# A change to a kernel

A Trainium2 kernel in Tile for eight cores. Each change is traced through the code before it is run; then its result is given, and at the end why.

## The reference

~~~python
import numpy as np
import jax
import jax.numpy as jnp
def _softmax(x, axis=-1):
    return jax.nn.softmax(x, axis=axis)
def _gelu(x):
    return jax.nn.gelu(x, approximate=True)
def _silu(x):
    return jax.nn.silu(x)
def _sigmoid(x):
    return jax.nn.sigmoid(x)
def _layernorm(x, axis=-1, eps=1e-05):
    m = jnp.mean(x, axis=axis, keepdims=True)
    v = jnp.var(x, axis=axis, keepdims=True)
    return (x - m) / jnp.sqrt(v + eps)
def _scatter_add(tgt, idx, src, axis=0):
    return tgt.at[idx].add(src)
def _segment_sum(src, seg, n):
    return jax.ops.segment_sum(src, seg, n)
kernel_name = 'mk_adj_preln_d1_adj_r2_a31870'
def setup_float32(seed: int=0):
    np.random.seed(seed)
    _w = jnp.asarray
    def _rec_inputs():
        import jax
        import jax.numpy as jnp
        _gk = jax.random.key(0)
        x = -0.001547 + 1.001 * jax.random.normal(jax.random.fold_in(_gk, 1), (1354, 64), jnp.float32)
        _w = (1.0 + jnp.arange(1354, dtype=jnp.float32)) ** (-0.5)
        _w = _w / _w.mean()
        _pij = jnp.clip(0.0118168 * _w[:, None] * _w[None, :], 0.0, 1.0)
        _a = jax.random.uniform(jax.random.fold_in(_gk, 2), (1354, 1354)) < _pij
        _a = jnp.logical_or(_a, jnp.eye(1354, dtype=bool))
        _af = _a.astype(jnp.float32)
        _af = _af * jax.random.uniform(jax.random.fold_in(_gk, 3), (1354, 1354), jnp.float32, 0.05, 1)
        adj = _af
        return (x, adj)
    x, adj = _rec_inputs()
    def _L0_gnn_setup():
        import jax, jax.numpy as jnp
        import numpy as np
        def _laplacian(A):
            d = jnp.sum(A, axis=-1)
            dinv = 1.0 / jnp.sqrt(d)
            return A * dinv[:, None] * dinv[None, :]
        def _poly(A, theta):
            t = jax.nn.sigmoid(theta)
            N = A.shape[-1]
            P = jnp.eye(N, dtype=A.dtype)
            seg = P
            for i in range(theta.shape[0]):
                seg = seg @ A
                P = P + seg * t[i]
            return P
        key = jax.random.key(0)
        k1, k2, k3, k4 = jax.random.split(key, 4)
        N, DIN, DOUT, K_CHEB = (2048, 64, 64, 2)
        return {'x': jax.random.normal(k1, (N, DIN), dtype=jnp.float32), 'A': jax.random.uniform(k2, (N, N), dtype=jnp.float32), 'theta': jax.random.normal(k3, (K_CHEB,), dtype=jnp.float32), 'W': jax.random.normal(k4, (DOUT, DIN), dtype=jnp.float32) / np.float32(np.sqrt(DIN)), 'b': jnp.zeros((DOUT,), dtype=jnp.float32), 'k': 4}
    _L0_gnn_all = _L0_gnn_setup()
    _L0_gnn_in = {k: v for k, v in _L0_gnn_all.items() if k in ('theta', 'W', 'b')}
    del _L0_gnn_all
    return {'x': x, 'adj': adj, 'L0_gnn_theta': _L0_gnn_in['theta'], 'L0_gnn_W': _L0_gnn_in['W'], 'L0_gnn_b': _L0_gnn_in['b']}
def reference_float32(x, adj, L0_gnn_theta, L0_gnn_W, L0_gnn_b):
    import jax
    import jax.numpy as jnp
    def _L0_gnn_ref(x, A, theta, W, b, k):
        import jax, jax.numpy as jnp
        import numpy as np
        def _laplacian(A):
            d = jnp.sum(A, axis=-1)
            dinv = 1.0 / jnp.sqrt(d)
            return A * dinv[:, None] * dinv[None, :]
        def _poly(A, theta):
            t = jax.nn.sigmoid(theta)
            N = A.shape[-1]
            P = jnp.eye(N, dtype=A.dtype)
            seg = P
            for i in range(theta.shape[0]):
                seg = seg @ A
                P = P + seg * t[i]
            return P
        S = _laplacian(A)
        S = _poly(S, theta)
        S = _laplacian(S)
        rank = jnp.argsort(jnp.argsort(-S, axis=-1), axis=-1)
        mask = jnp.where(rank < k, jnp.float32(1.0), jnp.float32(0.0))
        S = S * mask
        x = S @ x
        return x @ W.T + b
    h = jnp.maximum(_layernorm(x, axis=-1), 0.0)
    x = x + _L0_gnn_ref(h, adj, L0_gnn_theta, L0_gnn_W, L0_gnn_b, 4)
    return x
_drawn_inputs = setup_float32
def setup_float32(seed=0):
    import zlib
    import numpy as np
    out = dict(_drawn_inputs(seed))
    spreads = {'L0_gnn_b': (0.0, 0.1)}
    factors = {'L0_gnn_theta': 64.0}
    for name, (base, spread) in spreads.items():
        noise = np.random.default_rng([zlib.crc32(name.encode()), seed]).standard_normal(out[name].shape)
        drawn = base * np.exp(spread * noise) if base else spread * noise
        out[name] = jnp.asarray(drawn.astype(out[name].dtype))
    for name, factor in factors.items():
        out[name] = (out[name] * factor).astype(out[name].dtype)
    return out
def setup_inputs():
    return {k: jnp.asarray(v).astype(jnp.bfloat16) for k, v in setup_float32(0).items()}
def reference(**inputs):
    out = reference_float32(**{k: v.astype(jnp.float32) for k, v in inputs.items()})
    return jax.tree.map(lambda v: v.astype(jnp.bfloat16), out)
~~~

## The kernel

This version passes the check below.

~~~python
import numpy as np
import ml_dtypes
import concourse.bass as bass
from concourse import mybir
F32 = mybir.dt.float32
BF = mybir.dt.bfloat16
AL = mybir.AluOpType
AF = mybir.ActivationFunctionType
AX = mybir.AxisListType
N = 1354
NT = 11
B2 = 1018
KP = [128] * 8 + [112] * 3
BC = [512, 512, 330]
ZO = [0, 512, 768, 1024, 1226]
ZW = [512, 256, 256, 202, 128]
NEG = -(1.0 - 2.0 ** -22)
SWD = [256, 256, 224]
def input_shard_spec():
    return {}
def kernel(tc, ins, outs):
    nc = tc.nc
    x, A, theta, W, b = (ins[k] for k in ("x", "adj", "L0_gnn_theta", "L0_gnn_W", "L0_gnn_b"))
    out = outs[0]
    bf = ml_dtypes.bfloat16
    e2 = np.zeros((42, 98 + 336), np.float32)
    for i in range(42):
        e2[i, 98 + 112 * (i // 14) + i % 14] = 1.0
    e2_tab = nc.inline_tensor(e2.astype(bf), name="e2_tab")
    with tc.sbuf_pool(name="sb", bufs=1) as sb, tc.psum_pool(name="ps", bufs=1) as ps, tc.manual_schedule():
        def T(shape, dt, name):
            return sb.tile(shape, dt, name=name)
        def bank(name, tag, dt=F32):
            return ps.tile([128, 512 if dt == F32 else 1024], dt, name=name, tag=tag)
        Ac1 = T([128, N], BF, "Ac1")
        T2f = T([128, N], BF, "T2f")
        At = [T([128, NT, BC[i]], BF, f"At{i}") for i in range(3)]
        IB = T([128, 128], BF, "IB")
        E2 = T([106, 224], BF, "E2")
        SW = T([106, 106], F32, "SW")
        th = T([128, 2], BF, "th")
        t = T([128, 2], F32, "t")
        bb = T([128, 64], BF, "bb")
        Wn = T([64, 64], BF, "Wn")
        xo = T([128, 2, 64], BF, "xo")
        zl = T([128, 128], BF, "zl")
        on = T([128, 128], BF, "on")
        zr = T([128, 512], BF, "zr")
        KD = T([128, NT], F32, "KD")
        V2 = T([128, NT], BF, "V2")
        Q2 = T([128, 3, 2], BF, "Q2")
        QA = T([128, 8, 2], BF, "QA")
        qb2 = T([106, 736], F32, "qb2")
        g = T([128, NT, 64], BF, "g")
        YG1 = T([128, 8, 64], BF, "YG1")
        YG2 = T([112, 3, 64], BF, "YG2")
        own_d = T([128, 2], F32, "own_d")
        d1h = T([128, 3], F32, "d1h")
        eps = T([128, 1], F32, "eps")
        d2s = T([106, 1], F32, "d2s")
        dum = T([128, 1], F32, "dum")
        ee = T([128, 2], F32, "ee")
        nth = T([128, 2], F32, "nth")
        jnk = T([128, N], BF, "jnk")
        jnk2 = T([42, N], BF, "jnk2")
        qb = T([128, N], F32, "qb")
        Z1 = T([128, N + 32], F32, "Z1")
        Z2 = T([106, 736], F32, "Z2")
        def own1(src, c0, c1, i):
            return src[0:1024, c0:c1].rearrange("(p c) d -> p c d", c=8)[:, bass.ds(i, 1), :].rearrange(
                "p c d -> p (c d)")
        def own2(src, c0, c1, i):
            v = src[B2:N, c0:c1].rearrange("(t c p) d -> t c p d", t=3, c=8)
            return v[:, bass.ds(i, 1), :, :].rearrange("t c p d -> t (c p) d")
        def ktile(ap, s):
            if s < 8:
                return ap[:, 0:1024].rearrange("p (a c) -> p c a", c=8)[:, s, :]
            return ap[:, B2 + 112 * (s - 8):B2 + 112 * (s - 7)]
        hist = []
        def dma(depth, out_, in_, eng=None):
            i = (eng or nc.sync).dma_start(out=out_, in_=in_)
            if depth and len(hist) >= depth:
                tc.add_manual_dep(i.ins, hist[-depth].ins.name, mybir.DependencyInfo(
                    mybir.DependencyClass.Sync, mybir.DependencyReason.DATA), reason="pace loads")
            hist.append(i)
        def after(op):
            tc.add_manual_dep(hist[-1].ins, op.ins.name, mybir.DependencyInfo(
                mybir.DependencyClass.Sync, mybir.DependencyReason.DATA), reason="pace loads")
        def load(depth, s0, s1, i, eng=None):
            p = KP[s0]
            c0, c1 = 512 * i, 512 * i + BC[i]
            if s0 < 8:
                src = A[0:1024, c0:c1].rearrange("(a c) d -> a c d", c=8)[:, s0:s1, :]
            else:
                r = B2 + 112 * (s0 - 8)
                src = A[r:r + 112 * (s1 - s0), c0:c1].rearrange("(s a) d -> a s d", a=112)
            dma(depth, At[i][0:p, s0:s1, :], src, eng)
        nc.vector.memset(IB[:], 0.0)
        nc.vector.memset(zr[:], 0.0)
        nc.vector.memset(dum[:], 1.0)
        nc.vector.memset(ee[:], float(np.e))
        nc.vector.memset(KD[:, 8:NT], 1.0)
        nc.vector.memset(eps[:], 1e-5)
        nc.vector.memset(d2s[:], 0.0)
        nc.vector.memset(own_d[:], 1.0)
        nc.gpsimd.memset(zl[:], 0.0)
        nc.gpsimd.dma_start(out=th[:], in_=theta[:].unsqueeze(0).broadcast_to([128, 2]))
        nc.gpsimd.affine_select(out=IB[:], in_=IB[:], compare_op=AL.not_equal, fill=1.0, base=0,
                                pattern=[[-1, 128]], channel_multiplier=1)
        nc.vector.memset(Z2[:], 0.0)
        nc.vector.memset(qb2[:], 0.0)
        nc.vector.memset(SW[:], 0.0)
        nc.vector.memset(E2[:], 0.0)
        pidv = nc.vector.partition_id()
        for arm in tc.SwitchCoreId([mybir.EngineType.SP, mybir.EngineType.Pool], n=512):
            me = arm.logical % 8
            nc.gpsimd.dma_start(out=xo[:, 0, :], in_=own1(x, 0, 64, me))
            nc.gpsimd.dma_start(out=xo[0:42, 1, :], in_=own2(x, 0, 64, me))
            nc.sync.dma_start(out=Ac1[:, 0:1024], in_=own1(A, 0, 1024, me))
            nc.sync.dma_start(out=T2f[0:42, :], in_=own2(A, 0, N, me))
            nc.sync.dma_start(out=Ac1[:, 1024:N], in_=own1(A, 1024, N, me))
            for s in range(4):
                load(0, s, s + 1, 0)
            nc.sync.dma_start(out=T2f[64:106, 0:N - 4], in_=own2(A, 4, N, me))
            hist.clear()
        with tc.collective(replica_groups=[list(range(8))], sems=7,
                           shared_outs=[KD[:], V2[:], Q2[:], QA[:], g[:], YG1[:], YG2[:]]) as cc:
            sem = cc.sems
            def gather(i, o1, o2, K1, K2, K):
                i1 = cc.remote_dma_broadcast_einops(K1, o1, remote_sem=sem[i], repeat="R p f -> S p R f")
                i2 = cc.remote_dma_broadcast_einops(K2, o2, remote_sem=sem[i],
                                                    repeat="R (t p) f -> S (R p) t f", sizes={"p": 14})
                cc.wait_inc(sem[i], i1 + i2, acquire=[K[:]])
            nc.gpsimd.tensor_scalar(out=nth[:], in0=th[:], scalar1=-1.0, scalar2=88.0, op0=AL.mult, op1=AL.min)
            nc.gpsimd.tensor_tensor(out=nth[:], in0=ee[:], in1=nth[:], op=AL.pow)
            U1 = [bank(f"U1_{i}", f"u1_{i}") for i in range(2)] + [None, bank("U1_2", "u1_2")]
            U2 = [bank(f"U2_{i}", f"u2_{i}") for i in range(3)]
            for u, w in ((U1[0], 512), (U2[0], 256), (U1[1], 512), (U2[1], 256), (U2[2], 256), (U1[3], 512)):
                nc.tensor.matmul(u[:, 0:w], zl[:], zr[:, 0:w], start=True, stop=True, skip_group_check=True)
            def warm(n, w=512, i=3):
                for _ in range(n):
                    nc.tensor.matmul(U1[i][:, 0:w], zl[:], zr[:, 0:w], start=True, stop=True, skip_group_check=True)
            warm(1, 256)
            nc.scalar.activation(dum[:], dum[:], AF.Abs_reciprocal_sqrt)
            AT = T([128, NT, 170], BF, "AT")
            pA = bank("pA0", "A", BF)
            pB = bank("pB0", "B", BF)
            def rowsum(j, src, acc):
                return nc.vector.tensor_scalar(out=j, in0=src, scalar1=1.0, scalar2=0.0, op0=AL.mult, op1=AL.add,
                                        accum_out=acc)
            stt = T([128, 2, 6], F32, "stt")
            mv = T([128, 2, 2], F32, "mv")
            rs = T([128, 2], F32, "rs")
            hh = T([128, 2, 64], BF, "hh")
            hT = T([128, 256], BF, "hT")
            WT = T([128, 64], BF, "WT")
            go = T([128, 2, 64], BF, "go")
            xb = T([128, 2, 64], F32, "xb")
            PO = [128, 42]
            rdo = T([128, 2], F32, "rdo")
            sd = T([128, 2], F32, "sd")
            al = T([128, 2], F32, "al")
            ga = T([128, 2], F32, "ga")
            nc.scalar.activation(jnk[:, 0:448], Ac1[:, 0:448], AF.Identity, accum_out=d1h[:, 2:3])
            rowsum(jnk[:, 448:1024], Ac1[:, 448:1024], d1h[:, 0:1])
            r2 = nc.scalar.activation(jnk[:, 1024:N], Ac1[:, 1024:N], AF.Identity, accum_out=d1h[:, 1:2])
            rowsum(jnk2[:], T2f[0:42, :], own_d[0:42, 1:2])
            nc.vector.scalar_tensor_tensor(out=own_d[:, 0:1], in0=d1h[:, 0:1], scalar=d1h[:, 2:3], in1=d1h[:, 1:2],
                                           op0=AL.add, op1=AL.add)
            gather(0, own_d[:, 0:1], own_d[0:42, 1:2], KD[:, 0:8].unsqueeze(2), KD[0:112, 8:NT].unsqueeze(2), KD)
            for s in range(8):
                nc.tensor.transpose(pA[:, s * 128:(s + 1) * 128], ktile(Ac1[:], s), IB[:])
            pC = bank("pC0", "u1_2", BF)
            for s in range(8, NT):
                tc_ = nc.tensor.transpose(pC[0:112, (s - 8) * 128:(s - 7) * 128], ktile(Ac1[:], s), IB[:])
                gate = tc_ if s == 8 else gate
            for s in range(NT):
                nc.tensor.transpose(pB[0:KP[s], s * 42:(s + 1) * 42], ktile(T2f[0:42, :], s), IB[0:42, 0:42])
            load(0, 4, 5, 0)
            after(gate)
            for s in range(5, NT):
                load(6, s, s + 1, 0)
            for s0, s1 in ((0, 1), (1, 2), (2, 3), (3, 4), (4, 5), (5, 6), (6, 7), (7, 8), (8, 10), (10, 11)):
                load(6, s0, s1, 1)
            for s0, s1 in ((0, 2), (2, 4), (4, 6), (6, 8), (8, 10), (10, 11)):
                load(5, s0, s1, 2)
            def feat(r):
                p = PO[r]
                nc.vector.bn_stats(out=stt[0:p, r, :], in_=xo[0:p, r, :])
                nc.vector.bn_aggr(out=mv[0:p, r, :], in_=stt[0:p, r, :])
                nc.vector.tensor_scalar(out=hh[0:p, r, :], in0=xo[0:p, r, :], scalar1=mv[0:p, r, 0:1], scalar2=0.0,
                                        op0=AL.subtract, op1=AL.max)
            def pre1(i):
                nc.scalar.activation(U1[i][:, 0:ZW[i]], Ac1[:, ZO[i]:ZO[i] + ZW[i]], AF.Identity, scale=t[:, 0:1])
            def pre2(i):
                if i < 2:
                    for lo in (0, 64):
                        nc.scalar.activation(
                            U2[i][lo:lo + 42, 0:256].rearrange("p (a c) -> p a c", c=4),
                            T2f[lo:lo + 42, 512 * i:512 * i + 512].rearrange("p (a c) -> p a c", c=8)[:, :, 0:4],
                            AF.Identity, scale=t[lo:lo + 42, 0:1])
                else:
                    nc.scalar.activation(U2[i][0:42, 0:224], T2f[0:42, B2:1242], AF.Identity, scale=t[0:42, 0:1])
                    nc.scalar.activation(U2[i][64:106, 2:224], T2f[64:106, 1128:1350], AF.Identity,
                                         scale=t[64:106, 0:1])
            nc.scalar.copy(AT[:, 0:4, 42:170], pA[:, 0:512].rearrange("p (s c) -> p s c", c=128))
            nc.scalar.copy(AT[:, 4:8, 42:170], pA[:, 512:1024].rearrange("p (s c) -> p s c", c=128))
            nc.vector.tensor_scalar_add(nth[:], nth[:], 1.0)
            nc.vector.tensor_copy(AT[0:112, 8:NT, 42:170], pC[0:112, 0:384].rearrange("p (s c) -> p s c", c=128))
            nc.vector.reciprocal(t[:], nth[:])
            nc.vector.memset(AT[0:6, 8, 42:170], 0.0)
            nc.vector.tensor_copy(AT[:, 0:8, 0:42], pB[:, 0:336].rearrange("p (s c) -> p s c", c=42))
            rd = T([128, NT], F32, "rd")
            V1 = T([128, NT], BF, "V1")
            rdt = T([128, NT], F32, "rdt")
            nc.scalar.activation(V1[:], KD[:], AF.Abs_reciprocal_sqrt)
            nc.vector.tensor_copy(AT[0:112, 8:NT, 0:42], pB[0:112, 336:462].rearrange("p (s c) -> p s c", c=42))
            nc.vector.reciprocal(rd[:], KD[:])
            nc.vector.memset(AT[0:6, 8, 0:42], 0.0)
            nc.gpsimd.tensor_scalar_mul(rdt[:], rd[:], t[:, 1:2])
            def diag(i):
                lo, hi = ((0, 64), (64, 96), (96, 128))[i]
                v = U1[i][:, 0:ZW[i]].rearrange("p (a c) -> p a c", c=8)[lo:hi, :, bass.ds(pidv, 1)].rearrange(
                    "p a c -> p (a c)")
                nc.vector.scalar_tensor_tensor(out=v, in0=IB[lo:hi, lo:hi], scalar=own_d[lo:hi, 0:1], in1=v,
                                               op0=AL.mult, op1=AL.add)
            warm(2, i=1)
            def matvec(V, nm, tag):
                s_ = bank(nm, tag)
                for c, o in ((0, 42), (1, 0)):
                    for s in (0, 1, 2, 3, 4, 5, 6, 7, 9, 10, 8):
                        p = KP[s]
                        nc.tensor.matmul(s_[:, c:c + 1], AT[0:p, s, o:o + 128], V[0:p, s:s + 1],
                                         start=(s == 0), stop=(s == 8))
                return s_
            L = T([128, NT, 170], BF, "L")
            def lscale(s, eng, two=False):
                p = KP[s]
                if two:
                    eng.tensor_scalar(out=L[0:p, s, :], in0=AT[0:p, s, :], scalar1=rd[0:p, s:s + 1],
                                      scalar2=t[0:p, 1:2], op0=AL.mult, op1=AL.mult)
                elif eng is nc.scalar:
                    nc.scalar.activation(L[0:p, s, :], AT[0:p, s, :], AF.Identity, scale=rdt[0:p, s:s + 1])
                else:
                    eng.tensor_scalar_mul(L[0:p, s, :], AT[0:p, s, :], rdt[0:p, s:s + 1])
            def main1(i, ks):
                for s in ks:
                    nc.tensor.matmul(U1[i][:, 0:ZW[i]], L[0:KP[s], s, 42:170],
                                     At[ZO[i] // 512][0:KP[s], s, ZO[i] % 512:ZO[i] % 512 + ZW[i]],
                                     start=False, stop=(s == NT - 1), skip_group_check=True)
            def main2(i, ks):
                for s in ks:
                    p = KP[s]
                    kw = dict(start=False, stop=(s == NT - 1), skip_group_check=True)
                    if i < 2:
                        v = At[i][0:p, s, :].rearrange("p (a c) -> p a c", c=8)
                        nc.tensor.matmul(U2[i][0:42, 0:256], L[0:p, s, 0:42], v[:, :, 0:4], **kw)
                        nc.tensor.matmul(U2[i][64:106, 0:256], L[0:p, s, 0:42], v[:, :, 4:8], **kw)
                    else:
                        nc.tensor.matmul(U2[i][0:42, 6:168], L[0:p, s, 0:42], At[2][0:p, s, 0:162], **kw)
                        nc.tensor.matmul(U2[i][64:106, 56:224], L[0:p, s, 0:42], At[2][0:p, s, 162:330], **kw)
            pre1(0)
            lscale(0, nc.vector, True)
            lscale(1, nc.vector, True)
            nc.vector.reciprocal(rdo[:], own_d[:])
            mv1 = matvec(V1, "mv1", "A")
            lscale(2, nc.vector)
            Vo = T([128, 2], BF, "Vo")
            be = T([128, 2], F32, "be")
            nc.vector.tensor_mul(Vo[:], mv1[:, 0:2], rdo[:])
            gather(1, Vo[:, 0:1], Vo[0:42, 1:2], V2[:, 0:8].unsqueeze(2), V2[0:112, 8:NT].unsqueeze(2), V2)
            for s, e in ((3, 1), (4, 0), (5, 0), (6, 1)):
                lscale(s, nc.scalar if e else nc.vector)
            main1(0, range(0, 7))
            nc.gpsimd.dma_start(out=Wn[:], in_=W[:, :])
            nc.gpsimd.dma_start(out=d2s[64:106, :], in_=own_d[0:42, 1:2])
            for s, e in ((7, 0), (8, 0), (9, 1), (10, 0)):
                lscale(s, nc.scalar if e else nc.vector)
            nc.scalar.activation(sd[:], own_d[:], AF.Abs_reciprocal_sqrt)
            nc.vector.tensor_mul(sd[:], sd[:], own_d[:])
            nc.vector.tensor_scalar_mul(ga[:], sd[:], t[:, 0:1])
            nc.vector.tensor_scalar_mul(al[:], sd[:], t[:, 1:2])
            nc.vector.tensor_mul(be[:], mv1[:, 0:2], ga[:])
            nc.vector.tensor_add(be[:], be[:], own_d[:])
            pre1(1)
            pre2(0)
            diag(1)
            nc.vector.tensor_copy(d2s[0:42, :], own_d[0:42, 1:2])
            mv2 = matvec(V2, "mv2", "B")
            qo = T([128, 2], F32, "qo")
            Qo = T([128, 2, 2], BF, "Qo")
            for r in range(2):
                nc.scalar.activation(qo[:, r:r + 1], mv2[:, r:r + 1], AF.Abs_reciprocal_sqrt, scale=al[:, r:r + 1],
                                     bias=be[:, r:r + 1])
                with nc.allow_low_precision("high part of a two-part value"):
                    nc.vector.tensor_copy(Qo[:, r, 0:1], qo[:, r:r + 1])
                nc.vector.tensor_sub(Qo[:, r, 1:2], qo[:, r:r + 1], Qo[:, r, 0:1])
            inc = cc.remote_dma_broadcast_einops(QA[:], Qo[:, 0, :], remote_sem=sem[2], repeat="R p f -> S p R f")
            cc.wait_inc(sem[2], inc, acquire=[QA[:]])
            inc = cc.remote_dma_broadcast_einops(Q2[0:112, :, :], Qo[0:42, 1, :], remote_sem=sem[6],
                                                 repeat="R (t p) f -> S (R p) t f", sizes={"p": 14})
            cc.wait_inc(sem[6], inc, acquire=[Q2[:]])
            pidg = nc.gpsimd.partition_id()
            for o, a, c in ((0, 0, 0), (64, 168, 56)):
                nc.gpsimd.dma_start(out=E2[o:o + 42, c:c + 168], in_=e2_tab[:, bass.ds(98 + a - pidg * 14, 168)])
            pre2(1)
            main1(0, range(7, NT))
            pre2(2)
            nc.vector.memset(hT[:], 0.0)
            nc.vector.memset(WT[:], 0.0)
            feat(0)
            feat(1)
            for r in range(2):
                nc.scalar.activation(rs[0:PO[r], r:r + 1], mv[0:PO[r], r, 1:2], AF.Abs_reciprocal_sqrt, bias=eps[0:PO[r], :])
            nc.vector.memset(on[:], 1.0)
            diag(0)
            def qcopy(i, pq):
                nc.scalar.copy(qb[:, 512 * i:512 * i + BC[i]], pq[:, 0:BC[i]])
                c0 = 256 * i
                if i < 2:
                    v = qb[:, 512 * i:512 * i + 512].rearrange("p (a c) -> p a c", c=8)
                    for lo, c in ((0, 0), (64, 4)):
                        nc.gpsimd.tensor_copy(qb2[lo:lo + 42, c0:c0 + 256].rearrange("p (a c) -> p a c", c=4),
                                              v[lo:lo + 42, :, c:c + 4])
                else:
                    nc.gpsimd.tensor_copy(qb2[0:42, c0 + 6:c0 + 168], qb[0:42, 1024:1186])
                    nc.gpsimd.tensor_copy(qb2[64:106, c0 + 56:c0 + 224], qb[64:106, 1186:N])
            def expand01():
                pq = [bank("pq0", "A"), bank("pq1", "B")]
                for s in range(8):
                    for h in range(2):
                        for i in range(2):
                            r = slice(64 * i, 64 * i + 64)
                            nc.tensor.matmul(pq[i][:].rearrange("p (a c) -> p c a", c=8)[:, s, :],
                                             QA[r, s, h:h + 1].broadcast_to([64, 128]), IB[r, r],
                                             start=(h == 0), stop=(h == 1))
                return pq
            def expand2(tag):
                pq = bank("pq2", tag)
                for s in range(8, NT):
                    a = 6 if s == 8 else 0
                    c = B2 + 112 * (s - 8) + a - 1024
                    for h in range(2):
                        nc.tensor.matmul(pq[:, c:c + 112 - a], Q2[0:112, s - 8, h:h + 1].broadcast_to([112, 128]),
                                         IB[0:112, a:112], start=(h == 0), stop=(h == 1))
                return pq
            c2 = T([106, 48], F32, "c2")
            m2 = c2[:, 0:24].rearrange("p (a b) -> p a b", b=8)
            f1 = T([128, 8], F32, "f1")
            f2 = T([106, 8], F32, "f2")
            def zmul1(i):
                c0, c1 = ZO[i], ZO[i] + ZW[i]
                nc.vector.tensor_mul(Z1[:, c0:c1], U1[i][:, 0:ZW[i]], qb[:, c0:c1])
            def zmax1(i):
                nc.vector.max(out=Z1[:, N + 8 * i:N + 8 * i + 8], in_=Z1[:, ZO[i]:ZO[i] + ZW[i]])
            def zmul2(i):
                c0, w = 256 * i, SWD[i]
                nc.vector.tensor_mul(Z2[:, c0:c0 + w], U2[i][0:106, 0:w], qb2[:, c0:c0 + w])
            def zmax2(i):
                nc.vector.max(out=m2[:, i, :], in_=Z2[:, 256 * i:256 * i + SWD[i]])
            M1 = T([128, N], BF, "M1")
            M2 = T([106, 736], BF, "M2")
            MT1 = T([128, NT, 128], BF, "MT1")
            MT2 = T([128, 6, 106], BF, "MT2")
            R2 = T([106, 736], BF, "R2")
            D2 = T([106, 106], BF, "D2")
            R1 = T([128, 336], BF, "R1")
            S1 = T([128, 336], BF, "S1")
            D1 = T([128, 128], BF, "D1")
            nf1 = T([128, 1], F32, "nf1")
            nf2 = T([106, 1], F32, "nf2")
            def mask(Mt, Zt, f, c0, c1):
                nc.vector.scalar_tensor_tensor(out=Mt[:, c0:c1], in0=Zt[:, c0:c1], scalar=f[:, 3:4],
                                               in1=Zt[:, c0:c1], op0=AL.is_ge, op1=AL.mult)
            main2(0, range(0, NT))
            pf = bank("pf", "u1_2", BF)
            nc.tensor.transpose(pf[0:64, 0:128], hh[:, 0, :], IB[:])
            nc.tensor.transpose(pf[0:64, 128:170], hh[0:42, 1, :], IB[0:42, 0:42])
            nc.tensor.transpose(pf[0:64, 192:256], Wn[:], IB[0:64, 0:64])
            nc.scalar.copy(hT[0:64, 0:170], pf[0:64, 0:170])
            nc.scalar.copy(WT[0:64, :], pf[0:64, 192:256])
            pq = expand01()
            pq2 = expand2("u1_2")
            pg = pq2[:, 330:458]
            nc.tensor.matmul(pg[:, 0:64], hT[:, 0:128], WT[:], start=True, stop=True)
            nc.tensor.matmul(pg[:, 64:128], hT[:, 128:256], WT[:], start=True, stop=True)
            qcopy(0, pq[0])
            qcopy(1, pq[1])
            zmul1(0)
            zmul2(0)
            zmax1(0)
            zmax2(0)
            nc.vector.scalar_tensor_tensor(out=U2[2][0:106, 0:224], in0=E2[:], scalar=d2s[:], in1=U2[2][0:106, 0:224],
                                           op0=AL.mult, op1=AL.add)
            main1(1, range(NT))
            U1[3] = bank("U1_2b", "u1_0")
            main2(1, range(0, NT))
            nc.scalar.activation(go[:, 0, :], pg[:, 0:64], AF.Identity, scale=rs[:, 0:1])
            nc.scalar.activation(go[0:42, 1, :], pg[0:42, 64:128], AF.Identity, scale=rs[0:42, 1:2])
            qcopy(2, pq2)
            nc.gpsimd.tensor_copy(SW[0:42, 64:106], IB[0:42, 0:42])
            nc.gpsimd.tensor_copy(SW[64:106, 0:42], IB[64:106, 64:106])
            nc.gpsimd.dma_start(out=bb[:], in_=b[:].unsqueeze(0).broadcast_to([128, 64]))
            U1[2] = bank("U1_1b", "u2_0")
            pre1(2)
            diag(2)
            zmul1(1)
            zmul2(1)
            zmax2(1)
            U1.append(bank("U1_3", "u2_1"))
            pre1(3)
            pre1(4)
            nc.gpsimd.tensor_tensor(out=xb[:, 0, :], in0=xo[:, 0, :], in1=bb[:], op=AL.add)
            nc.gpsimd.tensor_tensor(out=xb[0:42, 1, :], in0=xo[0:42, 1, :], in1=bb[0:42], op=AL.add)
            gather(3, go[:, 0, :], go[0:42, 1, :], g[:, 0:8, :], g[0:112, 8:NT, :], g)
            nc.gpsimd.memset(g[0:6, 8, :], 0.0)
            main2(2, range(NT))
            zmul2(2)
            zmax2(2)
            zmax1(1)
            main1(2, range(0, 9))
            s_ = bank("sw", "B")
            nc.tensor.matmul(s_[0:106, 0:24], SW[:], c2[:, 0:24], start=True, stop=True)
            main1(2, range(9, NT))
            nc.vector.tensor_copy(c2[:, 24:48], s_[0:106, 0:24])
            nc.vector.max(out=f2[:], in_=c2[:])
            zmul1(2)
            nc.gpsimd.tensor_scalar_mul(nf2[:], f2[:, 3:4], NEG)
            nc.gpsimd.tensor_scalar(out=M2[:, 512:736], in0=Z2[:, 512:736], scalar1=f2[:, 3:4], scalar2=f2[:, 3:4],
                                    op0=AL.is_ge, op1=AL.mult)
            nc.gpsimd.tensor_scalar(out=D2[:], in0=IB[0:106, 0:106], scalar1=f2[:, 3:4], scalar2=0.5, op0=AL.mult,
                                    op1=AL.mult)
            nc.scalar.activation(R2[:], Z2[:], AF.Relu, bias=nf2[:])
            nc.scalar.activation(M2[:, 0:512], Z2[:, 0:512], AF.Sign, bias=nf2[:])
            zmax1(2)
            def rs_trans(pm, ks, D, n, ones, parts=(0, 1)):
                q = len(ks)
                o = pm[:, 0:q * 128].rearrange("p (s c) -> p s c", c=128)[:, :, 0:n]
                if ones and 0 in parts:
                    nc.tensor.matmul(o, on[0:n, :], D[:].unsqueeze(1).broadcast_to([n, q, n]), start=True, stop=False,
                                     skip_group_check=True)
                for h in parts:
                    for j, (a, b, p) in enumerate(ks):
                        nc.tensor.matmul(o[0:p, j, :], (a, b)[h], (IB, D)[h][0:n, 0:n],
                                         start=(not ones and h == 0 and j == 0), stop=(h == 1), skip_group_check=True)
            pms = []
            def mtrans2():
                for lo, hi, tag in ((4, 6, "u2_2"), (0, 2, "A"), (2, 4, "u1_2")):
                    pm = bank(f"pm2_{lo}", tag)
                    ks = []
                    for k in range(lo, hi):
                        if k < 4:
                            v = [X[:, 0:512].rearrange("p (a c) -> p c a", c=4)[:, k, :] for X in (R2, M2)]
                        else:
                            v = [X[:, 512 + 112 * (k - 4):624 + 112 * (k - 4)] for X in (R2, M2)]
                        ks.append((v[0], v[1], 128 if k < 4 else 112))
                    rs_trans(pm, ks, D2 if lo < 4 else IB, 106, lo < 4)
                    pms.append(pm)
            def mevac2(h):
                lo, hi, p = ((4, 6, 112), (0, 2, 128), (2, 4, 128))[h]
                nc.scalar.copy(MT2[0:p, lo:hi, :],
                               pms[h][0:p, 0:(hi - lo) * 128].rearrange("p (s c) -> p s c", c=128)[:, :, 0:106])
            main1(3, range(0, NT))
            main1(4, range(0, NT))
            zmul1(3)
            zmax1(3)
            mtrans2()
            mevac2(0)
            zmul1(4)
            nc.vector.max(out=f1[:], in_=Z1[:, ZO[4]:N + 32])
            def mask1(k0, k1):
                if k0 == 8:
                    nc.vector.scalar_tensor_tensor(out=M1[:, 1024:N], in0=Z1[:, 1024:N], scalar=f1[:, 3:4],
                                                   in1=Z1[:, 1024:N], op0=AL.is_ge, op1=AL.mult)
                    return
                z = Z1[:, 0:1024].rearrange("p (a c) -> p a c", c=8)[:, :, k0:k1]
                m = M1[:, 0:1024].rearrange("p (a c) -> p a c", c=8)[:, :, k0:k1]
                nc.vector.scalar_tensor_tensor(out=m, in0=z, scalar=f1[:, 3:4], in1=z, op0=AL.is_ge, op1=AL.mult)
            y1 = bank("y1", "B")
            y2 = bank("y2", "u1_1")
            prods = [(4, 0, 8), (4, 64, 9), (5, 0, 9), (5, 64, 10)]
            prods += [(k, o, k + (4 if o else 0)) for k in range(4) for o in (0, 64)]
            yo1 = T([128, 64], BF, "yo1")
            yo2 = T([42, 64], BF, "yo2")
            yt2 = T([42, 64], F32, "yt2")
            first1 = [True]
            def ymm1(ss, last=False):
                for s in ss:
                    nc.tensor.matmul(y1[:, 0:64], MT1[0:KP[s], s, :], g[0:KP[s], s, :], start=first1[0],
                                     stop=(last and s == ss[-1]))
                    first1[0] = False
            def trans1(tag, ss):
                pm = bank(f"pm1_{ss[0]}", tag, BF)
                for k, s in enumerate(ss):
                    nc.tensor.transpose(pm[0:KP[s], k * 128:(k + 1) * 128], ktile(M1[:], s), IB[:])
                return pm
            def evac1(pm, ss, eng):
                p = KP[ss[0]]
                d, v = MT1[0:p, ss[0]:ss[-1] + 1, :], pm[0:p, 0:len(ss) * 128].rearrange("p (s c) -> p s c", c=128)
                if eng is nc.scalar:
                    nc.scalar.copy(d, v)
                else:
                    nc.vector.tensor_copy(d, v)
            nc.gpsimd.tensor_scalar(out=S1[:], in0=Z1[:, B2:N], scalar1=f1[:, 3:4], scalar2=None, op0=AL.is_ge)
            mask1(0, 3)
            mask1(3, 6)
            mask1(6, 8)
            mevac2(1)
            nc.scalar.activation(nf1[:], f1[:, 3:4], AF.Identity, scale=-1.0)
            mevac2(2)
            nc.scalar.activation(R1[:], Z1[:, B2:N], AF.Relu, bias=nf1[:])
            nc.scalar.activation(D1[:], IB[:], AF.Identity, scale=f1[:, 3:4])
            for k, (c, o, s) in enumerate(prods):
                nc.tensor.matmul(y2[0:42, 0:64], MT2[0:KP[s], c, o:o + 42], g[0:KP[s], s, :], start=(k == 0),
                                 stop=(k == len(prods) - 1))
            pmA = trans1("u2_0", (0, 1, 2))
            evac1(pmA, (0, 1, 2), nc.scalar)
            nc.scalar.activation(yt2[:], y2[0:42, 0:64], AF.Identity, scale=qo[0:42, 1:2])
            pm = bank("pm1_8", "u1_0")
            kc = [(R1[:, 112 * k:112 * k + 112], S1[:, 112 * k:112 * k + 112], 112) for k in range(3)]
            rs_trans(pm, kc, D1, 128, False, (0,))
            pmB = trans1("u2_1", (3, 4, 5))
            evac1(pmB, (3, 4, 5), nc.vector)
            rs_trans(pm, kc, D1, 128, False, (1,))
            nc.scalar.copy(MT1[0:112, 8:NT, :], pm[0:112, 0:384].rearrange("p (s c) -> p s c", c=128))
            pmC = trans1("A", (6, 7))
            evac1(pmC, (6, 7), nc.vector)
            nc.gpsimd.tensor_tensor(out=yo2[:], in0=yt2[:], in1=xb[0:42, 1, :], op=AL.add)
            i2 = cc.remote_dma_broadcast_einops(YG2[:], yo2[:], remote_sem=sem[4],
                                                repeat="R (t p) f -> S (R p) t f", sizes={"p": 14})
            ymm1((0, 1, 2))
            ymm1((3, 4, 5))
            ymm1((8, 9, 10))
            ymm1((6, 7), True)
            nc.vector.scalar_tensor_tensor(out=yo1[:], in0=y1[:, 0:64], scalar=qo[:, 0:1], in1=xb[:, 0, :],
                                           op0=AL.mult, op1=AL.add)
            i1 = cc.remote_dma_broadcast_einops(YG1[:], yo1[:], remote_sem=sem[5], repeat="R p f -> S p R f")
            cc.wait_inc(sem[4], i2, acquire=[YG2[:]])
            cc.wait_inc(sem[5], i1, acquire=[YG1[:]])
        nc.scalar.dma_start(out=out[1130:N, :].rearrange("(t p) d -> p t d", p=112), in_=YG2[:, 1:3, :])
        nc.scalar.dma_start(out=out[1024:1130, :], in_=YG2[6:112, 0, :])
        nc.sync.dma_start(out=out[0:1024, :].rearrange("(p c) d -> p c d", c=8), in_=YG1[:])
~~~

## The check

Each version is built for the chip and then run in the instruction-level simulator with its race detector on. The run must end, and the outputs must be finite and agree with the reference within bounds. A version can fail by a data race, a semaphore race, a deadlock, NaN or inf, wrong values, a read of memory that it has not written, or a refusal by the build. The simulator fills memory that was never written with NaN and refuses most reads of bytes that still belong to an earlier tile. Tile gives a tile its slot at its first write; tiles of one tag take their slots in the order in which the code first writes them, while other ready work may be reordered; a deadlock over slots is found when the kernel is built. The race detector takes semaphore waits and drains, with what follows from them, as order. Queue order serves between TensorE's matmuls and transposes, except in the row-tile case below; on another engine it does not order a compute instruction's write after an earlier compute instruction's read, whatever the distance. It also counts as data races, when nothing orders them, two engines on one PSUM bank and 32-partition quadrant, reads included; two matmuls from different row tiles of one tiling mode into one bank and quadrant; and two Pool instructions in which different Q7 cores both read or both write the same 16 partitions, the cores being counted from each operand's start partition. A wait on an engine's compute instruction covers its earlier compute instructions. Most reads of SBUF or PSUM bytes last written under another tensor's name are refused, padding included.

## Change 1, to the kernel above

~~~diff
--- before.py
+++ after.py
@@ -54,6 +54,8 @@
         g = T([128, NT, 64], BF, "g")
         YG1 = T([128, 8, 64], BF, "YG1")
         YG2 = T([112, 3, 64], BF, "YG2")
+        hm = T([128, 1], F32, "hm")
+        V8 = T([128, 1], BF, "V8")
         own_d = T([128, 2], F32, "own_d")
         d1h = T([128, 3], F32, "d1h")
         eps = T([128, 1], F32, "eps")
@@ -101,6 +103,8 @@
         nc.vector.memset(ee[:], float(np.e))
         nc.vector.memset(KD[:, 8:NT], 1.0)
         nc.vector.memset(eps[:], 1e-5)
+        nc.vector.memset(hm[:], 1.0)
+        nc.vector.memset(hm[0:6], 0.0)
         nc.vector.memset(d2s[:], 0.0)
         nc.vector.memset(own_d[:], 1.0)
         nc.gpsimd.memset(zl[:], 0.0)
@@ -208,15 +212,14 @@
             nc.vector.tensor_scalar_add(nth[:], nth[:], 1.0)
             nc.vector.tensor_copy(AT[0:112, 8:NT, 42:170], pC[0:112, 0:384].rearrange("p (s c) -> p s c", c=128))
             nc.vector.reciprocal(t[:], nth[:])
-            nc.vector.memset(AT[0:6, 8, 42:170], 0.0)
-            nc.vector.tensor_copy(AT[:, 0:8, 0:42], pB[:, 0:336].rearrange("p (s c) -> p s c", c=42))
             rd = T([128, NT], F32, "rd")
             V1 = T([128, NT], BF, "V1")
             rdt = T([128, NT], F32, "rdt")
+            nc.vector.reciprocal(rd[:], KD[:])
             nc.scalar.activation(V1[:], KD[:], AF.Abs_reciprocal_sqrt)
+            nc.vector.tensor_copy(AT[:, 0:8, 0:42], pB[:, 0:336].rearrange("p (s c) -> p s c", c=42))
             nc.vector.tensor_copy(AT[0:112, 8:NT, 0:42], pB[0:112, 336:462].rearrange("p (s c) -> p s c", c=42))
-            nc.vector.reciprocal(rd[:], KD[:])
-            nc.vector.memset(AT[0:6, 8, 0:42], 0.0)
+            nc.gpsimd.tensor_mul(V8[:], V1[:, 8:9], hm[:])
             nc.gpsimd.tensor_scalar_mul(rdt[:], rd[:], t[:, 1:2])
             def diag(i):
                 lo, hi = ((0, 64), (64, 96), (96, 128))[i]
@@ -224,13 +227,14 @@
                     "p a c -> p (a c)")
                 nc.vector.scalar_tensor_tensor(out=v, in0=IB[lo:hi, lo:hi], scalar=own_d[lo:hi, 0:1], in1=v,
                                                op0=AL.mult, op1=AL.add)
-            warm(2, i=1)
+            warm(1, 160, i=1)
+            warm(1, i=1)
             def matvec(V, nm, tag):
                 s_ = bank(nm, tag)
                 for c, o in ((0, 42), (1, 0)):
                     for s in (0, 1, 2, 3, 4, 5, 6, 7, 9, 10, 8):
                         p = KP[s]
-                        nc.tensor.matmul(s_[:, c:c + 1], AT[0:p, s, o:o + 128], V[0:p, s:s + 1],
+                        nc.tensor.matmul(s_[:, c:c + 1], AT[0:p, s, o:o + 128], V8[0:p, :] if V is V1 and s == 8 else V[0:p, s:s + 1],
                                          start=(s == 0), stop=(s == 8))
                 return s_
             L = T([128, NT, 170], BF, "L")
@@ -268,6 +272,7 @@
             Vo = T([128, 2], BF, "Vo")
             be = T([128, 2], F32, "be")
             nc.vector.tensor_mul(Vo[:], mv1[:, 0:2], rdo[:])
+            nc.vector.memset(AT[0:6, 8, :], 0.0)
             gather(1, Vo[:, 0:1], Vo[0:42, 1:2], V2[:, 0:8].unsqueeze(2), V2[0:112, 8:NT].unsqueeze(2), V2)
             for s, e in ((3, 1), (4, 0), (5, 0), (6, 1)):
                 lscale(s, nc.scalar if e else nc.vector)
~~~

### Trace

1. The diff in order.
 - New SBUF tiles `hm` [128,1] F32 and `V8` [128,1] BF sit between `YG2` and `own_d`.
 - Two vector memsets set `hm` to 1 and its rows 0..5 to 0.
 - Both early memsets of `AT[0:6, 8, ...]` go. The vector `reciprocal(rd, KD)` now precedes both `pB` copies.
 - A Pool `tensor_mul` writes `V8` from `V1[:, 8:9]` and `hm`.
 - `warm(2, i=1)` becomes a 160-column and a 512-column matmul on `U1[1]`, tag `u1_1`.
 - `matvec` takes `V8[0:p, :]` when `V is V1` and `s == 8`.
 - One `memset(AT[0:6, 8, :])` on vector follows the `Vo` multiply.

2. `hm` first. `memset(hm[:], 1.0)` writes all 128 partitions, then `memset(hm[0:6], 0.0)` overwrites rows 0..5, a [6,1] view starting at partition 0. Both are on vector, over one tracked tile, so the second write is a recorded dependency on the first. Afterwards hm rows 0..5 are 0 and rows 6..127 are 1. No byte is left unwritten before the Pool read.

3. Is the `V8` operation legal and fed? The operands are `V1[:, 8:9]` (bf16, 16 bytes into the row, aligned to 2), `hm` (F32) and output `V8` (bf16). All lie in SBUF, so the Trainium skill's bar on Pool access to PSUM is not touched. `V1` is written whole by `activation(V1[:], KD[:], ...)`, which precedes in the code. KD columns 8..10 hold 1.0 from the memset and then the gathered sums in rows 0..111, so every V1 entry is finite, including rows 0..5 of column 8. The result is 0 in rows 0..5 and exactly V1 elsewhere, since multiplying by 1.0 loses nothing. All operands start at partition 0, so core k touches only partitions 16k..16k+15 and shares none with another core.

4. Does `reciprocal(rd, KD)` ahead of the `pB` copy make a cycle? It needs `wait_inc(sem[0], ...)`, which needs `own_d` from all cores. `own_d` comes from `scalar_tensor_tensor` and `rowsum(jnk2, ...)`, both earlier on vector, with the scalar sums earlier on scalar. The PE transposes into `pB` do not depend on KD. The two `pB` copies are postponed, and with them the 0:42 columns of AT and the release of `pB`, whose tag `B` is next claimed by `mv2`, much later. `mv1` takes tag `A`, freed by the two scalar copies of `pA`, which stand before V1 on scalar. Pool's V8 waits on V1 and its `rdt` on rd and t; neither takes data from the PE. No loop closes.

5. The warm matmuls: `U1[1]` was initialised at width 512. Now a 160-wide start=True matmul clears the bank's bits and sets columns 0..159, and the second, 512 wide, clears again and sets columns 0..511 with zeros. By the Trainium skill's PSUM page a later write without `first_mm` accumulates where the bit is set. `pre1(1)` seeds columns 0..255 and `main1(1)` uses start=False, so all 256 bits it needs are set. The last state equals the old one. No other engine touches that bank until `pre1(1)`, which depends on these writes.

6. Matvec 1 by hand. The s order is 0,1,...,7,9,10,8. For c=0, o=42, s=0: `AT[0:128, 0, 42:170]` with `V1[0:128, 0:1]`, start. Middle, s=7: `V1[0:128, 7:8]`. Last, s=8: `AT[0:112, 8, 42:170]` with `V8[0:112, :]`, stop. For c=1, o=0 the columns are 0..127, covered by the 0:42 copy and part of the 42:170 copy.
 Suspicion: are rows 0..5 of s=8 now unwritten or NaN? `pC[0:112, 0:128]` is filled by a transpose of `ktile(Ac1, 8)`, columns 1018..1129, and copied to `AT[0:112, 8:NT, 42:170]`; the `pB` side does the same for 0:42. They are finite adjacency values, duplicates of columns 1018..1023. Times 0 they contribute 0, the same sum as zeroed rows times V1. The [112,128] by [112,1] shapes match, and `V is V1` compares the same tile object, since the call is `matvec(V1, "mv1", "A")`.

7. Does the new memset overwrite AT while the PE still reads it? `memset(AT[0:6, 8, :])` stands after `tensor_mul(Vo[:], mv1[:, 0:2], rdo[:])`, also on vector. That multiply needs column 1 of mv1, so it waits on the c=1, s=8 matmul, the last of matvec 1, and a wait on an engine's compute instruction covers its earlier compute instructions. The memset also has its own tracked dependence on the AT reads. Vector's own earlier reads `lscale(0)`, `lscale(1)` and `lscale(2)` cover s=0..2, disjoint from s=8. The two vector copies that wrote these bytes preceded the matmuls that the PE has finished. This overwrite is ordered.

8. Does every later reader see zeros? `lscale(8)` runs on vector after the memset and reads `AT[0:112, 8, :]`: L rows 0..5 become 0 times a finite rdt, so `main1` and `main2` do not count rows 1018..1023 twice. `matvec(V2, ...)` takes `V[0:p, s:s+1]`, since V is V2, and relies on the AT zeros, written well before. `lscale(3)` and `lscale(6)` on scalar touch s=3 and 6 only. The memset spans 0:170, the union of the two removed spans 42:170 and 0:42, so no column is missed.

9. Remaining places. `rd` is still written before its readers: `rdt` on Pool, `lscale(0, nc.vector, True)` and `lscale(1, nc.vector, True)`. `nth` and `t` keep their order, with `t` ahead of `rdt`. The semaphores and shared outputs are unaltered, and all cores allocate alike. The two added tiles take a few bytes per partition. The mixed bf16 and F32 inputs of V8 are the one form that is new on Pool; the Trainium skill does not say they must match for a plain multiply, and the cores compute elementwise in fp32. A residual doubt stays there.

10. Weighing: the riskiest new access is the late write of `AT[0:6, 8, :]` against matvec 1's reads, closed by the `Vo` multiply's dependence on the last matmul. The next risk, double counting through unzeroed rows, is closed by V8 for matvec 1 and by the memset before `lscale(8)`. No fault survives; the forecast is a pass, with a small doubt over the mixed-dtype Pool multiply.

Verdict before the run: it passes the check (chance of passing: 88 in 100).

### Result

The version passed the check.

## Why change 1 passed

A near version gave wrong values:

~~~text
AssertionError: relative error 8.330578e-02 > 2e-2
assert 0.0833057824224479 < 0.02
~~~

From that version to this one (the hunks that bear on the fault; 10 others are left out):

~~~diff
--- before.py
+++ after.py
@@ -227,6 +228,6 @@
                 nc.vector.scalar_tensor_tensor(out=v, in0=IB[lo:hi, lo:hi], scalar=own_d[lo:hi, 0:1], in1=v,
                                                op0=AL.mult, op1=AL.add)
+            warm(1, 160, i=1)
             warm(1, i=1)
-            warm(1, 128, i=1)
             def matvec(V, nm, tag):
                 s_ = bank(nm, tag)
~~~

The change could most easily have broken in the bank of `U1[1]`. `pre1(1)` seeds columns 0..255 from ScalarE, `diag(1)` adds the diagonal, and `main1(1)` then accumulates with `start=False`. The Trainium skill gives the deciding rule: a `first_mm` matmul clears the has_written bits of the whole 2 KiB bank on the quadrants it writes and sets only its own columns. Writes by ScalarE and VectorE leave the bits alone, and a matmul without `first_mm` overwrites where the bit is clear.

This version runs `warm(1, 160, i=1)` and then `warm(1, i=1)`. The last one is 512 wide, so bits 0..255 are set and the seed is added to.

The near version ends with `warm(1, 128, i=1)`, which leaves the bits of columns 128..255 clear. There the s=0 matmul of `main1(1)` replaces the seed, and only the later s add. Adjacency columns 640..767 lose their `t[:, 0:1]` term for the first row block, and own rows 80..95 lose the diagonal added by `diag(1)`. Top-4 selection and output then go wrong, without NaN, matching `relative error 8.330578e-02 > 2e-2`. The message names no tensor, so the tie rests on the code and that rule.

The trace in hindsight. The forecast was right. Step 5 decided it: the wide warm matmul comes last and "`main1(1)` uses start=False, so all 256 bits it needs are set". A recount agrees: `ZW[1]` is 256 and the last warm width is 512. Steps 6 to 8 close the other real risk, the rows 0..5 of s=8: `V8` is zero there for the first matvec, and the memset follows the last matmul that `Vo` needs and precedes `lscale(8)`. Step 10 ranks the late memset as riskiest and does not list the warm order, though step 5 had closed it. The pass settles, for the build and simulator, the doubt in step 9 over the bf16 and F32 inputs of the Pool multiply; on a chip it is not run.

To carry over. When warm-up or zeroing matmuls with `start=True` on a bank are resized or reordered, check the width of the last one against the columns that ScalarE or VectorE later seeds for a `start=False` accumulation.
